# Graph network with relation messages, attention, selective scan and feed-forward

A Trainium2 kernel in raw Bass, and a series of changes to it. Each change is traced through the code, then its result is given.

The kernel handles 625 nodes with 256 features and 10000 edges, as `NT` = 5 tiles of `T` = 125 nodes and `ET` = 80 chunks of 125 edges. The vector engine builds one-hot matrices of the edge ends, the tensor engine accumulates the edge counts in `PS`, and the scalar and vector engines copy them to `CT`. For each of `R` = 16 relations the tensor engine fills PSUM banks 0 to 2 or 3 to 5 in turn, the scalar and vector engines gate slices 0 to 1 and 2 to 4 into `ystage`, and the sync engine stores the result to `table`. GpSimd then gathers edge rows, which the scalar and vector engines weight with `edgew` and split into high and low halves for the tensor engine to sum; attention, a 16-state scan and a feed-forward part follow. Every engine has its own instruction stream, and order between engines comes from named semaphores, with `link` making one engine wait for its own earlier instruction.

## The inputs

The reference program's inputs, by name, type and shape:

~~~text
x: float32 [625, 256]
src: int32 [10000]
dst: int32 [10000]
edge_type_16: int32 [10000]
edge_weight: float32 [10000]
edge_weight1: float32 [10000, 1]
node_vec: float32 [625]
L0_gnn_W0: float32 [512, 256]
L0_gnn_b0: float32 [256]
L0_gnn_W1: float32 [512, 256]
L0_gnn_b1: float32 [256]
L0_gnn_W2: float32 [512, 256]
L0_gnn_b2: float32 [256]
L0_gnn_Wf: float32 [1024, 256]
L0_gnn_bf: float32 [256]
L1_gnn_weight: float32 [16, 256, 256]
L1_gnn_gate_weight: float32 [16, 256, 1]
L2_gnn_Wp: float32 [128, 256]
L2_gnn_bp: float32 [128]
L2_gnn_W1: float32 [256, 128]
L2_gnn_b1: float32 [256]
L2_gnn_W2: float32 [256, 128]
L2_gnn_b2: float32 [256]
L3_gnn_gat_w: float32 [256, 256]
L3_gnn_gat_a_src: float32 [4, 64]
L3_gnn_gat_a_tgt: float32 [4, 64]
L3_gnn_gat_b: float32 [256]
L3_gnn_ln_local_g: float32 [256]
L3_gnn_ln_local_b: float32 [256]
L3_gnn_ln_global_g: float32 [256]
L3_gnn_ln_global_b: float32 [256]
L3_gnn_ln2_g: float32 [256]
L3_gnn_ln2_b: float32 [256]
L3_gnn_in_proj_w: float32 [512, 256]
L3_gnn_conv_w: float32 [256, 4]
L3_gnn_conv_b: float32 [256]
L3_gnn_x_proj_w: float32 [48, 256]
L3_gnn_dt_proj_w: float32 [256, 16]
L3_gnn_dt_proj_b: float32 [256]
L3_gnn_A_log: float32 [256, 16]
L3_gnn_D_param: float32 [256]
L3_gnn_out_proj_w: float32 [256, 256]
L3_gnn_wl: float32 [256, 256]
L3_gnn_wg: float32 [256, 256]
L3_gnn_ff1_w: float32 [512, 256]
L3_gnn_ff1_b: float32 [512]
L3_gnn_ff2_w: float32 [256, 512]
L3_gnn_ff2_b: float32 [256]
~~~

## The kernel

This version passes the check below. Parts that the changes do not touch are left out, as marked.

~~~python
from contextlib import ExitStack
import numpy as np
import concourse.bass as bass
from concourse import mybir
ALU = mybir.AluOpType
ACT = mybir.ActivationFunctionType
F32 = mybir.dt.float32
F16 = mybir.dt.float16
I32 = mybir.dt.int32
AX_X = mybir.AxisListType.X
ds = bass.ds
N = 625
T = 125
NT = N // T
E = 10000
ET = E // T
D = 256
C = D // 128
R = 16
Q = 128
NH, FH = 4, 64
NS = 16
RK = 16
DB = RK + 2 * NS
K4 = 4
EPS = 1e-5
BANK = 512
FAR = -1.0e30
PC = {}
# ... lines 30 to 34 left out
PCOLS = at
ROW = {name: i for i, name in enumerate(["bf", "b1", "b2", "gat_b", "a_src", "lnl_g", "lnl_b", "lng_g", "lng_b",
                                         "ln2_g", "ln2_b", "ff2_b"])}
NROW = len(ROW)
# ... lines 39 to 44 left out
W3COLS = at
def pieces(lo, hi):
    out = []
    while lo < hi:
        end = min(hi, (lo // BANK + 1) * BANK)
        out.append((lo, end))
        lo = end
    return out
def gnn_kernel(nc, x_in, edge_int, edge_flt, noise, pcols_in, rows_in, w0_in, w1_in, gw_in, w2_in, w3_in, dtw_in,
               out, table, table2):
    ctx = ExitStack()
    with ctx:
        def sb(name, shape, dt=F32):
            return ctx.enter_context(nc.sbuf_tensor(name, shape, dt))
        sems = {}
        def S(name):
            if name not in sems:
                sems[name] = ctx.enter_context(nc.semaphore(name))
            return sems[name]
        ident = sb("ident", [128, 128])
        ones = sb("ones", [128, 128])
        iota = sb("iota", [128, N], F16)
        pcol = sb("pcol", [128, 1])
        ncol = sb("ncol", [128, NT])
        edgei = sb("edgei", [T, 3, ET], I32)
        edgef = sb("edgef", [T, 3, ET])
        edgew = sb("edgew", [T, 2, ET])
        idxf = sb("idxf", [T, ET])
        idx = sb("idx", [T, ET], I32)
        x = sb("x", [T, NT, D])
        hn = sb("hn", [T, NT, D])
        CT = sb("CT", [T, NT, N])
        CTf = CT[:, :, :].rearrange("p s n -> p (s n)")
        pcols = sb("pcols", [128, PCOLS])
        rows = sb("rows", [128, NROW, D])
        key = sb("key", [T, NT])
        noise_sb = sb("noise_sb", [T, NT])
        deg = sb("deg", [T, NT])
        rank = sb("rank", [T, NT])
        rank2 = sb("rank2", [T, NT])
        st = sb("st", [T, NT, 6])
        mv = sb("mv", [T, NT, 2])
        ve = sb("ve", [T, NT])
        sd = sb("sd", [T, NT])
        rstd = sb("rstd", [T, NT])
        small = sb("small", [T, 64])
        dtw = sb("dtw", [RK, D])
        Aneg = sb("Aneg", [128, C, NS])
        half = sb("half", [128, 2])
        atgt = sb("atgt", [128, NH])
        A0 = sb("A0", [128, 25000])
        A1 = sb("A1", [128, 17025])
        PS = ctx.enter_context(nc.psum_tensor("PS", [128, 8 * BANK], F32))
        def a0(lo, n, rows_=128):
            return A0[0:rows_, lo:lo + n]
        def a1(lo, n, rows_=128):
            return A1[0:rows_, lo:lo + n]
        def cut(ap, k):
            return ap.rearrange("p (k n) -> p k n", k=k)
# ... lines 104 to 117 left out
        GR = 8
# ... lines 119 to 127 left out
        P = a0(0, 12500, T).rearrange("p (s h n) -> p s h n", s=NT, h=NH)
        V = a0(12500, 5000, T).rearrange("p (j h n) -> p j h n", j=2, h=NH)
# ... lines 130 to 142 left out
        PT = cut(a0(0, NT * N, T), NT)
# ... lines 144 to 168 left out
        def row(name):
            return rows[0:T, ROW[name]:ROW[name] + 1, :].to_broadcast([T, NT, D])
        def pc(name, c=0):
            return pcols[:, PC[name] + c:PC[name] + c + 1]
        def W(name, n):
            return w3[:, W3[name]:W3[name] + n]
        def nat(b, s):
            return PS[0:T, b * BANK + s * D:b * BANK + s * D + D]
        def nat_all(b):
            return PS[0:T, b * BANK:b * BANK + NT * D].rearrange("p (s n) -> p s n", s=NT)
        def tr(b, c, rows_=128):
            return PS[0:rows_, (b + 2 * c) * BANK:(b + 2 * c) * BANK + N]
        block = ctx.enter_context(nc.Block())
        @block.sync
        def _(sp):
            sp.dma_start(edgei[:, :, :], edge_int).then_inc(S("edges_in"), 16)
            sp.dma_start(x[:, :, :], x_in.rearrange("(s p) f -> p s f", p=T)).then_inc(S("x_in"), 16)
            sp.dma_start(edgew[:, :, :], edge_flt).then_inc(S("edgew_in"), 16)
            sp.dma_start(pcols[:, :], pcols_in).then_inc(S("params_in"), 16)
            sp.dma_start(a1(0, 5120), w0_in).then_inc(S("w0_in"), 16)
            sp.dma_start(rows[:, :, :], rows_in.partition_broadcast(128)).then_inc(S("rows_in"), 16)
            sp.dma_start(noise_sb[:, :], noise).then_inc(S("noise_in"), 16)
            sp.dma_start(dtw[:, :], dtw_in).then_inc(S("params_in"), 16)
            sp.wait_ge(S("l0_mm_done"), 1)
            sp.wait_ge(S("wd_ready"), 3)
            for r in range(4):
                sp.dma_start(wring[:, r], w1_in[:, r]).then_inc(S(f"wr_in{r}"), 16)
            sp.dma_start(gw, gw_in).then_inc(S("gw_in"), 16)
            sp.dma_start(w2, w2_in).then_inc(S("w2_in"), 16)
            sp.dma_start(w3, w3_in).then_inc(S("w3_in"), 16)
            def store_rows(r, j):
                sp.wait_ge(S("y_act"), r + 1)
                sp.wait_ge(S("y_dve"), r + 1)
                sp.dma_start(table[ds(r, 1)].rearrange("r (p s) n -> p (r s) n", s=NT),
                             ystage[:, j % 2]).then_inc(S(f"y_stored{j % 2}"), 16)
            with sp.Fori(0, R // 4 - 1) as i:
                for j in range(4):
                    store_rows(i * 4 + j, j)
                    sp.wait_ge(S("y_mm"), i * 4 + j + 1)
                    sp.dma_start(wring[:, j], w1_in[:, ds(i * 4 + j + 4, 1)].rearrange("p r c n -> p (r c) n")
                                 ).then_inc(S(f"wr_in{j}"), 16)
            for j in range(4):
                store_rows(R - 4 + j, j)
            for j in range(2):
                sp.wait_ge(S(f"y_stored{j}"), 16 * R // 2)
            sp.sem_inc(S("table_ready"), 1)
            sp.wait_ge(S("hpn_ready"), 1)
            sp.dma_start(table2.rearrange("(p s) n -> p s n", s=NT), hpn).then_inc(S("table2_in"), 16)
            sp.wait_ge(S("table2_in"), 16)
            sp.sem_inc(S("table2_ready"), 1)
            sp.wait_ge(S("out_ready"), 1)
            sp.dma_start(out.rearrange("(s p) f -> p s f", p=T), x[:, :, :]).then_inc(S("out_done"), 16)
            sp.wait_ge(S("out_done"), 16)
        @block.gpsimd
        def _(pool):
# ... lines 224 to 232 left out
            def gather(dst, src, index, base):
                for t in range(ET):
                    if base + t >= GR:
                        pool.wait_ge(S("lo_ready"), base + t - GR + 1)
                    pool.indirect_dma_start(dst[:, t % GR], None, src, bass.IndirectOffsetOnAxis(index[:, t:t + 1], 0)
                                            ).then_inc(S(f"gathered{t % GR}"), 16)
# ... lines 239 to 241 left out
            for n in range(NS):
                for c in range(C):
# ... lines 244 to 246 left out
                    if k >= 2:
                        pool.wait_ge(S("y_added"), k - 1)
                    pool.tensor_tensor(hc[:, c], hs[:, c], Cs[:, n % 2], ALU.mult).then_inc(S("hc_ready"), 1)
        @block.scalar
        def _(act):
            count = [0]
            def link(ins):
                count[0] += 1
                ins.then_inc(S("act_chain"), 1)
                act.wait_ge(S("act_chain"), count[0])
            def norm_sqrt(k):
                act.wait_ge(S("var_ready"), k)
                act.activation(sd[:, :], ve[:, :], ACT.Sqrt).then_inc(S("std_ready"), 1)
            norm_sqrt(1)
            act.wait_ge(S("tr_done"), 1)
            for c in range(C):
                act.activation(hTs[0][:, c], PS[:, 2 * c * BANK:2 * c * BANK + 640]
                               .rearrange("p (s n) -> p s n", s=NT)[:, :, 0:T], ACT.Relu).then_inc(S("hT_ready"), 1)
            act.wait_ge(S("ohs_used"), 4 + ET)
            act.activation(CTf[:, 0:4 * BANK], PS[0:T, 0:4 * BANK], ACT.Copy).then_inc(S("CT_act"), 1)
            for l in range(3):
                act.wait_ge(S("g_mm"), l + 1)
                act.activation(g, nat_all(0), ACT.Copy).then_inc(S("g_ready"), 1)
                for c in range(C):
                    act.wait_ge(S("pre_masked"), C * l + c + 1)
                    act.activation(hTs[l + 1][:, c], tmp[:, c], ACT.Relu).then_inc(S("hT_ready"), 1)
            def relu_transposed(k, dst):
                act.wait_ge(S("tr_done"), k)
                for c in range(C):
                    act.activation(dst[:, c], PS[:, 2 * c * BANK:2 * c * BANK + 640]
                                   .rearrange("p (s n) -> p s n", s=NT)[:, :, 0:T], ACT.Relu
                                   ).then_inc(S("hT_ready"), 1)
            norm_sqrt(2)
            relu_transposed(2, hT)
            act.wait_ge(S("gate_mm"), 1)
            act.activation(gate, PS[0:T, 6 * BANK:6 * BANK + NT * R].rearrange("p (s r) -> p s r", s=NT),
                           ACT.Sigmoid).then_inc(S("gate_ready"), 1)
            act.wait_ge(S("gate_ready"), 1)
            with act.Fori(0, R // 2) as i:
                for j in range(2):
                    r = i * 2 + j
                    act.wait_ge(S("y_mm"), r + 1)
                    act.wait_ge(S(f"y_stored{j}"), 16 * i)
                    for s in range(2):
                        last = act.activation(ystage[:, j, s], nat(3 * j, s), ACT.Copy,
                                              scale=gate[:, s, ds(r, 1)])
                    last.then_inc(S("y_act"), 1)
            def high_halves(base, width, wcol):
                with act.Fori(0, ET // GR) as i:
                    for j in range(GR):
                        t = i * GR + j
                        act.wait_ge(S(f"gathered{j}"), 16 * (base // GR + i + 1))
                        act.wait_ge(S("split_free"), base + t + 1)
                        act.activation(hilo[:, j % 4, 0, 0:width], gath[:, j, 0:width], ACT.Copy,
                                       scale=edgew[:, wcol, ds(t, 1)]).then_inc(S("hi_ready"), 1)
            act.wait_ge(S("edgew_in"), 16)
            high_halves(0, D, 1)
            norm_sqrt(3)
            relu_transposed(3, hT)
            act.wait_ge(S("q_mm"), 1)
            act.activation(qT, tr(0, 0), ACT.Relu, bias=pc("bp")).then_inc(S("qT_ready"), 1)
            act.wait_ge(S("qT_ready"), 1)
            act.activation(hpT, qT, ACT.Square).then_inc(S("hpT_ready"), 1)
            act.wait_ge(S("hpn_mm"), 1)
            act.activation(hpn, PS[0:T, 2 * BANK:2 * BANK + NT * Q].rearrange("p (s n) -> p s n", s=NT),
                           ACT.Copy).then_inc(S("hpn_ready"), 1)
            high_halves(ET, Q, 0)
            act.wait_ge(S("split_free"), 4 + 2 * ET)
# ... lines 315 to 317 left out
            act.wait_ge(S("proj_mm"), 1)
            act.activation(projn[:, :, :, 0:FH], nat_all(4).rearrange("p s (h f) -> p s h f", h=NH), ACT.Copy
                           ).then_inc(S("projn_ready"), 1)
            act.wait_ge(S("projT_mm"), 1)
            for c in range(C):
                act.activation(projT[:, c], tr(0, c), ACT.Copy).then_inc(S("projT_ready"), 1)
            act.wait_ge(S("stgt_mm"), 1)
            act.activation(stgt, PS[0:T, 0:NH * N].rearrange("p (h n) -> p h n", h=NH), ACT.Copy
# ... lines 326 to 343 left out
            keyB_ps = PS[0:T, 0:640].rearrange("p (s n) -> p s n", s=NT)[:, :, 0:T]
            act.activation(keyB.rearrange("p (s n) -> p s n", s=NT), keyB_ps, ACT.Copy).then_inc(S("keyB_ready"), 1)
            act.wait_ge(S("keyB_mm"), 2)
            act.activation(keyB.rearrange("p (s n) -> p s n", s=NT), keyB_ps, ACT.Copy).then_inc(S("keyB_ready"), 1)
            act.wait_ge(S("xs_mm"), 1)
            for c in range(C):
                act.activation(xsT[:, c], tr(4, c), ACT.Copy).then_inc(S("xsT_ready"), 1)
            act.wait_ge(S("xpad"), 1)
            act.wait_ge(S("in_mm"), 1)
            for c in range(C):
                act.activation(xcp[:, c, 3:3 + N], tr(0, c), ACT.Copy).then_inc(S("xcp_ready"), 1)
            for c in range(C):
                act.activation(zT[:, c], tr(4, c), ACT.Silu).then_inc(S("zT_ready"), 1)
            for c in range(C):
                act.wait_ge(S("conv_done"), c + 1)
                act.activation(xc[:, c], xc[:, c], ACT.Silu, bias=pc("conv_b", c)).then_inc(S("xc_ready"), 1)
            act.wait_ge(S("dbc_mm"), 1)
            act.activation(dbc, tr(0, 0, DB), ACT.Copy).then_inc(S("dbc_ready"), 1)
            act.wait_ge(S("sp_abs"), 1)
            act.activation(hs, dBx, ACT.Exp, scale=-1.0).then_inc(S("sp_exp"), 1)
            act.wait_ge(S("sp_w"), 1)
            act.activation(Cs, hc, ACT.Ln).then_inc(S("sp_ln"), 1)
            act.wait_ge(S("dt_ready"), 1)
            act.wait_ge(S("A_ready"), 1)
            for n in range(NS):
# ... lines 369 to 375 left out
                if n >= 2:
                    act.wait_ge(S("scanned"), C * (n - 1))
                act.activation(Bs[:, n % 2], tr(0, 0), ACT.Copy).then_inc(S("B_ready"), 1)
                act.wait_ge(S("C_mm"), n + 1)
                if n >= 2:
                    act.wait_ge(S("hc_ready"), C * (n - 1))
                act.activation(Cs[:, n % 2], tr(2, 0), ACT.Copy).then_inc(S("C_ready"), 1)
            act.wait_ge(S("yn_mm"), 1)
            act.activation(yn, nat_all(0), ACT.Copy).then_inc(S("yn_ready"), 1)
            norm_sqrt(6)
            for k, dst in ((5, hlT), (6, haT)):
# ... lines 387 to 398 left out
            for m in range(2 * C):
                act.wait_ge(S("ff1_mm"), m + 1)
                act.activation(f1T[:, m], tr(0, m), ACT.Relu, bias=pc("ff1_b", m)).then_inc(S("f1_ready"), 1)
            norm_sqrt(7)
        @block.tensor
        def _(pe):
            mm = pe.matmul
            def transposes(src, k):
                for c in range(C):
                    for s in range(NT):
                        last = pe.transpose(PS[:, 2 * c * BANK + 128 * s:2 * c * BANK + 128 * s + T],
                                            src[:, s, 128 * c:128 * c + 128], ident[0:T, 0:T])
                last.then_inc(S("tr_done"), 1)
            def wide(out_at, rows_, ops, last_sem=None):
                for lo, hi in pieces(out_at, out_at + N):
                    for i, (l, r) in enumerate(ops):
                        last = mm(PS[0:rows_, lo:hi], l, r[:, lo - out_at:hi - out_at],
                                  start=i == 0, stop=i == len(ops) - 1)
                return last
# ... lines 418 to 421 left out
            def count_edges(t, j, first):
                pe.wait_ge(S("onehots"), 2 * (t + 1))
                banks = set()
                for s in range(NT):
                    for lo, hi in pieces(s * N, s * N + N):
                        fresh = first and lo // BANK not in banks
                        banks.add(lo // BANK)
                        last = mm(PS[0:T, lo:hi], ohs[:, j, s * T:s * T + T],
                                  ohd[:, ds(t * N + lo - s * N, hi - lo)],
                                  start=fresh, stop=False, skip_group_check=True)
                return last
# ... lines 433 to 435 left out
            with pe.Fori(1, ET // 4) as i:
                for j in range(4):
                    count_edges(i * 4 + j, j, False).then_inc(S("ohs_used"), 1)
            pe.wait_ge(S("CT_act"), 1)
            pe.wait_ge(S("CT_dve"), 1)
            pe.wait_ge(S("ones_ready"), 1)
            wide(0, 128, [(ones[0:T, :], CT[:, s]) for s in range(NT)]).then_inc(S("cnt_mm"), 1)
            pe.wait_ge(S("w0_in"), 16)
            pe.wait_ge(S("cnt_used"), 1)
# ... lines 445 to 461 left out
            for s in range(NT):
                for k in range(4 * C):
                    last = mm(nat(0, s), hTs[k // C][:, k % C, s * T:s * T + T], wf[:, k],
                              start=k == 0, stop=k == 4 * C - 1)
            last.then_inc(S("l0_mm_done"), 1)
# ... lines 467 to 470 left out
            def spread(c, s):
                return hT[:, c].rearrange("p (n s) -> p s n", s=NT)[:, s]
            for s in range(NT):
                for c in range(C):
                    last = mm(PS[0:T, 6 * BANK + s * R:6 * BANK + s * R + R], spread(c, s), gw[:, c],
                              start=c == 0, stop=c == C - 1)
            last.then_inc(S("gate_mm"), 1)
            def relation(i, j, first):
                pe.wait_ge(S(f"wr_in{j}"), 16 * (i + 1))
                if not first:
                    pe.wait_ge(S("y_act"), i * 4 + j - 1)
                    pe.wait_ge(S("y_dve"), i * 4 + j - 1)
                for s in range(NT):
                    for c in range(C):
                        last = mm(nat(3 * (j % 2), s), spread(c, s), wring[:, j, c], start=c == 0, stop=c == C - 1)
                last.then_inc(S("y_mm"), 1)
            for j in range(4):
                relation(0, j, j < 2)
            with pe.Fori(1, R // 4) as i:
                for j in range(4):
                    relation(i, j, False)
            pe.wait_ge(S("y_act"), R)
            pe.wait_ge(S("y_dve"), R)
            def add_messages(t, j, first):
                pe.wait_ge(S("hi_ready"), t + 1)
                pe.wait_ge(S("lo_ready"), t + 1)
                for d in range(NT):
                    for k in range(2):
                        last = mm(nat(0, d), ohd[:, ds(t * N + d * T, T)], hilo[:, j, k],
                                  start=first and k == 0 and d % 2 == 0, stop=False, skip_group_check=True)
                return last
            pe.sem_inc(S("split_free"), 4)
# ... lines 503 to 517 left out
            def add_squares(t, j, first):
                pe.wait_ge(S("hi_ready"), ET + t + 1)
                pe.wait_ge(S("lo_ready"), ET + t + 1)
                for lo, hi in pieces(0, N):
                    for k in range(2):
                        last = mm(PS[:, lo:hi], hilo[:, j, k, 0:Q], ohd[:, ds(t * N + lo, hi - lo)],
                                  start=first and k == 0, stop=False, skip_group_check=True)
                return last
# ... lines 526 to 531 left out
            for s in range(NT):
                mm(nat(2, s), qT[:, s * T:s * T + T], w2[:, 256:512], start=True, stop=False)
                last = mm(nat(2, s), aggT[:, s * T:s * T + T], w2[:, 512:768], start=False, stop=True)
            last.then_inc(S("l2_mm"), 1)
            pe.wait_ge(S("w3_in"), 16)
# ... lines 537 to 540 left out
            for s in range(NT):
                for c in range(C):
                    last = mm(nat(4, s), hT[:, c, s * T:s * T + T], gatw[:, c], start=c == 0, stop=c == C - 1)
            last.then_inc(S("proj_mm"), 1)
            for m in range(C):
                last = wide(2 * m * BANK, 128, [(gatw[:, c, 128 * m:128 * m + 128], hT[:, c]) for c in range(C)])
            last.then_inc(S("projT_mm"), 1)
            pe.wait_ge(S("projT_ready"), 2)
            pe.wait_ge(S("projn_ready"), 1)
            pe.wait_ge(S("atgt_ready"), 1)
            for h in range(NH):
                a = atgt[:, h:h + 1].to_broadcast([128, T])
                for lo, hi in pieces(h * N, h * N + N):
                    last = mm(PS[0:T, lo:hi], a, projT[:, h // 2, lo - h * N:hi - h * N],
                              start=True, stop=True)
            last.then_inc(S("stgt_mm"), 1)
            pe.wait_ge(S("mx_ready"), 1)
            pe.transpose(PS[0:T, 7 * BANK:7 * BANK + T], m1.to_broadcast([T, T]), ident[0:T, 0:T]
                         ).then_inc(S("mxT"), 1)
            pe.wait_ge(S("p_ready"), NT)
            for d in range(NT):
                for h in range(NH):
                    for s in range(NT):
                        last = mm(PS[0:T, d * BANK + h * 65:d * BANK + h * 65 + 65], P[:, s, h, d * T:d * T + T],
                                  projn[:, s, h], start=s == 0, stop=s == NT - 1)
            last.then_inc(S("att_mm"), 1)
            pe.wait_ge(S("att_used"), 1)
            def along_columns(col):
                for s in range(NT):
                    last = pe.transpose(PS[0:T, s * 128:s * 128 + T], col[:, s:s + 1].to_broadcast([T, T]),
                                        ident[0:T, 0:T])
                last.then_inc(S("keyB_mm"), 1)
# ... lines 573 to 594 left out
            def add_states(n):
                for c in range(C):
                    pe.wait_ge(S("hc_ready"), C * n + c + 1)
                    for lo, hi in pieces(0, N):
                        last = mm(tr(4, c)[:, lo:hi], ident[:, :], hc[:, c, lo:hi],
                                  start=n == 0, stop=n == NS - 1, skip_group_check=True)
                    last.then_inc(S("y_added"), 1)
            for n in range(NS):
                for k, (name, first) in enumerate((("B", RK), ("C", RK + NS))):
                    if n:
                        pe.wait_ge(S(f"{name}_ready"), n)
                    pick = ident[0:DB, first + n:first + n + 1].to_broadcast([DB, 128])
                    wide(2 * k * BANK, 128, [(pick, dbc)]).then_inc(S(f"{name}_mm"), 1)
                if n:
                    add_states(n - 1)
# ... lines 610 to 646 left out
            for s in range(NT):
                for k in range(2 * C):
                    last = mm(nat(0, s), f1T[:, k, s * T:s * T + T], w2_[:, k], start=k == 0, stop=k == 2 * C - 1)
            last.then_inc(S("ff2_mm"), 1)
        @block.vector
        def _(dve):
            count = [0]
            def link(ins):
                count[0] += 1
                ins.then_inc(S("dve_chain"), 1)
                dve.wait_ge(S("dve_chain"), count[0])
            def norm(src, dst, k):
                for s in range(NT):
                    last = dve.bn_stats(st[:, s], src[:, s])
                link(last)
                for s in range(NT):
                    last = dve.bn_aggr(mv[:, s], st[:, s])
                link(last)
                dve.tensor_scalar(ve[:, :], mv[:, :, 1], EPS, None, ALU.add).then_inc(S("var_ready"), 1)
                dve.wait_ge(S("std_ready"), k)
                link(dve.reciprocal(rstd[:, :], sd[:, :]))
                for s in range(NT):
                    last = dve.tensor_scalar(dst[:, s], src[:, s], mv[:, s, 0:1], rstd[:, s:s + 1],
                                             ALU.subtract, ALU.mult)
                return last
            dve.wait_ge(S("iota_ready"), 3)
            dve.tensor_scalar(ident[:, :], iota[:, 0:128], pcol[:, 0:1], None, ALU.is_equal
                              ).then_inc(S("ident_ready"), 1)
            dve.wait_ge(S("edges_in"), 16)
            link(dve.tensor_copy(edgef[:, :, :], edgei[:, :, :]))
            dve.wait_ge(S("x_in"), 16)
            norm(x, hn, 1).then_inc(S("hn_ready"), 1)
            link(dve.tensor_scalar(idxf[:, :], edgef[:, 2], float(N), None, ALU.mult))
            link(dve.tensor_tensor(idxf[:, :], idxf[:, :], edgef[:, 0], ALU.add))
            dve.tensor_copy(idx[:, :], idxf[:, :]).then_inc(S("idx_ready"), 1)
            with dve.Fori(0, ET // 4) as i:
                for j in range(4):
                    t = i * 4 + j
                    dve.tensor_scalar(ohd[:, ds(t * N, N)], iota[0:T, :], edgef[:, 1, ds(t, 1)], None, ALU.is_equal
                                      ).then_inc(S("onehots"), 1)
                    dve.wait_ge(S("ohs_used"), t + 1)
                    dve.tensor_scalar(ohs[:, j], iota[0:T, :], edgef[:, 0, ds(t, 1)], None, ALU.is_equal
                                      ).then_inc(S("onehots"), 1)
            dve.wait_ge(S("w0_in"), 16)
            for l in range(3):
                dve.tensor_tensor(wl0[l][:, 0:2], wl0[l][:, 0:2], wl0[l][:, 2:4], ALU.subtract
                                  ).then_inc(S("wd_ready"), 1)
            dve.wait_ge(S("ohs_used"), 4 + ET)
            dve.tensor_copy(CTf[:, 4 * BANK:], PS[0:T, 4 * BANK:NT * N]).then_inc(S("CT_dve"), 1)
            dve.wait_ge(S("cnt_mm"), 1)
            link(dve.tensor_scalar(rcB, tr(0, 0), 1.0, None, ALU.max))
            dve.tensor_scalar(zB, tr(0, 0), 1.0, None, ALU.min).then_inc(S("cnt_used"), 1)
            link(dve.reciprocal(rcB, rcB))
            dve.wait_ge(S("CT_dve"), 1)
            dve.tensor_tensor(CTn, CT[:, :, :], A1[0:T, 12650:12650 + N].rearrange("p (s n) -> p s n", s=1)
                              .to_broadcast([T, NT, N]), ALU.mult).then_inc(S("CTn_ready"), 1)
            link(dve.tensor_reduce(deg[:, :], CT[:, :, :], AX_X, ALU.add))
            dve.wait_ge(S("noise_in"), 16)
            link(dve.tensor_tensor(key[:, :], deg[:, :], noise_sb[:, :], ALU.add))
            dve.wait_ge(S("rows_in"), 16)
            link(dve.tensor_tensor(x[:, :, :], x[:, :, :], row("bf"), ALU.add))
            dve.wait_ge(S("params_in"), 32)
            dve.tensor_scalar(half[:, 0:1], pcol[:, :], float(FH), None, ALU.is_lt)
            link(dve.tensor_scalar(half[:, 1:2], pcol[:, :], float(FH), None, ALU.is_ge))
            for c in range(C):
                last = dve.tensor_scalar(atgt[:, 2 * c:2 * c + 2], half[:, :], pc("a_tgt", c), None, ALU.mult)
            last.then_inc(S("atgt_ready"), 1)
            for l in range(3):
                for c in range(C):
                    dve.wait_ge(S("pre_mm"), C * l + c + 1)
                    if l:
                        dve.wait_ge(S("hT_ready"), C * l + c + 1)
                    dve.scalar_tensor_tensor(tmp[:, c], tr(3, c), pc(f"b{l}", c), zB, ALU.add, ALU.mult
                                             ).then_inc(S("pre_masked"), 1)
            dve.wait_ge(S("l0_mm_done"), 1)
            link(dve.tensor_tensor(x[:, :, :], x[:, :, :], nat_all(0), ALU.add))
            norm(x, hn, 2).then_inc(S("hn_ready"), 1)
            dve.wait_ge(S("gate_ready"), 1)
            with dve.Fori(0, R // 2) as i:
                for j in range(2):
                    r = i * 2 + j
                    dve.wait_ge(S("y_mm"), r + 1)
                    dve.wait_ge(S(f"y_stored{j}"), 16 * i)
                    dve.tensor_tensor(ystage[:, j, 2:5], nat_all(3 * j)[:, 2:5],
                                      gate[:, 2:5, ds(r, 1)].to_broadcast([T, 3, D]), ALU.mult
                                      ).then_inc(S("y_dve"), 1)
            def low_halves(base, width, wcol):
                with dve.Fori(0, ET // GR) as i:
                    for j in range(GR):
                        t = i * GR + j
                        dve.wait_ge(S("hi_ready"), base + t + 1)
                        dve.scalar_tensor_tensor(hilo[:, j % 4, 1, 0:width], gath[:, j, 0:width],
                                                 edgew[:, wcol, ds(t, 1)], hilo[:, j % 4, 0, 0:width],
                                                 ALU.mult, ALU.subtract).then_inc(S("lo_ready"), 1)
            dve.wait_ge(S("edgew_in"), 16)
            low_halves(0, D, 1)
            dve.wait_ge(S("split_free"), 4 + ET)
            link(dve.scalar_tensor_tensor(x[:, :, :], nat_all(0), 0.0, x[:, :, :], ALU.max, ALU.add))
            norm(x, hn, 3).then_inc(S("hn_ready"), 1)
            low_halves(ET, Q, 0)
            link(dve.tensor_tensor(x[:, :, :], x[:, :, :], row("b1"), ALU.add))
            link(dve.tensor_tensor(x[:, :, :], x[:, :, :], row("b2"), ALU.add))
            dve.wait_ge(S("l2_mm"), 1)
            link(dve.tensor_tensor(x[:, :, :], x[:, :, :], nat_all(2), ALU.add))
            link(norm(x, hn, 4))
            dve.tensor_scalar(hn[:, :, :], hn[:, :, :], 0.0, None, ALU.max).then_inc(S("hn_ready"), 1)
            dve.memset(projn[:, :, :, FH:FH + 1], 1.0).then_inc(S("projn_one"), 1)
            dve.tensor_scalar(far, CT[:, :, :], 0.0, FAR, ALU.is_equal, ALU.mult).then_inc(S("far_ready"), 1)
            dve.wait_ge(S("projn_ready"), 1)
            sa4 = sa.rearrange("p s (h f) -> p s h f", h=NH)
            asrc = rows[0:T, ROW["a_src"]:ROW["a_src"] + 1, :].to_broadcast([T, NT, D]) \
                .rearrange("p s (h f) -> p s h f", h=NH)
            link(dve.tensor_tensor(sa4, projn[:, :, :, 0:FH], asrc, ALU.mult))
            dve.tensor_reduce(ssrc, sa4, AX_X, ALU.add).then_inc(S("ssrc_ready"), 1)
            dve.wait_ge(S("far_ready"), 1)
# ... lines 762 to 790 left out
            link(dve.tensor_tensor(sa, sa, row("gat_b"), ALU.add))
            dve.tensor_scalar(sb_, sa, 0.0, None, ALU.min).then_inc(S("elu_in"), 1)
            link(dve.tensor_scalar(sa, sa, 0.0, None, ALU.max))
            dve.wait_ge(S("elu_exp"), 1)
# ... lines 795 to 815 left out
            for c in range(C):
                dve.wait_ge(S("xcp_ready"), c + 1)
                link(dve.tensor_scalar(xc[:, c], xcp[:, c, 0:N], pc("conv_w", K4 * c), None, ALU.mult))
                for k in range(1, K4):
                    last = dve.scalar_tensor_tensor(xc[:, c], xcp[:, c, k:k + N], pc("conv_w", K4 * c + k), xc[:, c],
                                                    ALU.mult, ALU.add)
                    if k < K4 - 1:
                        link(last)
                last.then_inc(S("conv_done"), 1)
            dve.wait_ge(S("A_exp"), 1)
            dve.tensor_scalar(Aneg[:, :, :], Aneg[:, :, :], -1.0, None, ALU.mult).then_inc(S("A_ready"), 1)
            dve.wait_ge(S("dt_mm"), 1)
            for c in range(C):
                last = dve.tensor_scalar(dtx[:, c], tr(4, c), pc("dt_b", c), None, ALU.add)
            link(last)
            dve.scalar_tensor_tensor(dBx, dtx, -1.0, dtx, ALU.mult, ALU.max).then_inc(S("sp_abs"), 1)
            link(dve.tensor_scalar(dt, dtx, 0.0, None, ALU.max))
            dve.wait_ge(S("sp_exp"), 1)
            dve.tensor_scalar(hc, hs, 1.0, None, ALU.add).then_inc(S("sp_w"), 1)
            dve.wait_ge(S("sp_w"), 1)
            link(dve.scalar_tensor_tensor(dBx, hc, -1.0, hs, ALU.add, ALU.subtract))
            dve.wait_ge(S("sp_ln"), 1)
            link(dve.tensor_tensor(Cs, Cs, dBx, ALU.subtract))
            link(dve.tensor_tensor(dt, dt, Cs, ALU.add))
            dve.tensor_tensor(dtx, dt, xc, ALU.mult).then_inc(S("dt_ready"), 1)
            dve.wait_ge(S("dt_ready"), 1)
            for n in range(NS):
                dve.wait_ge(S("B_ready"), n + 1)
                for c in range(C):
                    last = dve.tensor_tensor(dBx[:, c], dtx[:, c], Bs[:, n % 2], ALU.mult)
                link(last)
                for c in range(C):
                    k = C * n + c
                    dve.wait_ge(S("dA_ready"), k + 1)
                    if n:
                        dve.wait_ge(S("hc_ready"), k - C + 1)
                    dve.tensor_tensor_scan(hs[:, c], dA[:, n % 2, c], dBx[:, c], 0.0, ALU.mult, ALU.add
                                           ).then_inc(S("scanned"), 1)
                dve.wait_ge(S("scanned"), C * (n + 1))
            dve.wait_ge(S("y_added"), C * NS)
            for c in range(C):
                last = dve.scalar_tensor_tensor(xc[:, c], xc[:, c], pc("D", c), tr(4, c), ALU.mult, ALU.add)
            link(last)
            dve.tensor_tensor(xc, xc, zT, ALU.mult).then_inc(S("yT_ready"), 1)
            dve.wait_ge(S("back_mm"), 1)
            link(dve.tensor_tensor(sa, hn[:, :, :], nat_all(4), ALU.add))
# ... lines 862 to 877 left out
def kernel(x, src, dst, edge_type_16, edge_weight, edge_weight1, node_vec, L1_gnn_weight, L1_gnn_gate_weight, **w):
# ... lines 879 to 881 left out
    def edges(a):
        return np.asarray(a).reshape(ET, T).T
    def chunks(a):
        a = np.asarray(a)
        return a.reshape(-1, 128, a.shape[1]).transpose(1, 0, 2).reshape(128, -1)
    def vec(name):
        return f[name].reshape(-1, 128).T
# ... lines 889 to 912 left out
    args = [nc.dram_tensor("in_" + name, a.shape, mybir.dt.from_np(a.dtype), kind="ExternalInput").ap()
            for name, a in arrays.items()]
    out = nc.dram_tensor("out_x", (N, D), F32, kind="ExternalOutput").ap()
    table = nc.dram_tensor("table", (R, N, D), F32, kind="Internal").ap()
    table2 = nc.dram_tensor("table2", (N, Q), F32, kind="Internal").ap()
# ... lines 918 to 920 left out
~~~

## The check

Each version is built for the chip and then run in the instruction-level simulator with its race detector on. The run must end, and the outputs must be finite and agree with the reference within bounds. A version can fail by a data race (a PSUM bank conflict among them), a semaphore race, a deadlock, NaN or inf, wrong values, a read of memory that it has not written, or a refusal by the build. The simulator fills memory that was never written with NaN and refuses most reads of bytes that still belong to an earlier tile.

## Change 1, to the kernel above

~~~diff
--- before.py
+++ after.py
@@ -299,7 +299,6 @@
                         act.wait_ge(S("split_free"), base + t + 1)
                         act.activation(hilo[:, j % 4, 0, 0:width], gath[:, j, 0:width], ACT.Copy,
                                        scale=edgew[:, wcol, ds(t, 1)]).then_inc(S("hi_ready"), 1)
-            act.wait_ge(S("edgew_in"), 16)
             high_halves(0, D, 1)
             norm_sqrt(3)
             relu_transposed(3, hT)
~~~

The change removes the scalar engine's wait on `edgew_in` before `high_halves(0, D, 1)`, leaving the vector engine's own wait in place. Two things are to be checked: whether some other wait on the scalar engine's path orders the DMA into `edgew` before `high_halves` first reads it as `scale`, and whether the `edgew` reads in `low_halves` remain ordered after that DMA.

`sp.dma_start(edgew[:, :, :], edge_flt)` writes 125 partitions. The Trainium skill, page "DMA: Bandwidth & Descriptors", says that a sync-queue DMA uses the lowest-numbered k engines, where k is the largest number up to 16 that divides the slowest dimension of both sides, and that an engine's semaphore increment lands only after all its earlier writes. With 125, k is at most 5. The later stores from `ystage[:, j % 2]` to `table` have 125 on both sides, so they use engines 0 to 4.

The scalar engine runs `act.wait_ge(S(f"y_stored{j}"), 16 * i)` in the relation loop. At `i` = 1, `j` = 0 the 16 comes from relation 0's store alone, since relation 2's store needs this engine's third `y_act`. All five increments have landed, and the `edgew` bytes before them. `high_halves` comes later on the same queue.

The vector engine keeps `dve.wait_ge(S("edgew_in"), 16)`, the full count of the one DMA, ahead of both `low_halves` calls. That wait also leaves the increment of `edgew_in` waited for before the program ends.

Verdict: it passes the check.

Result: the version passed the check.

## Change 2, to the kernel above

~~~diff
--- before.py
+++ after.py
@@ -738,7 +738,6 @@
                         dve.scalar_tensor_tensor(hilo[:, j % 4, 1, 0:width], gath[:, j, 0:width],
                                                  edgew[:, wcol, ds(t, 1)], hilo[:, j % 4, 0, 0:width],
                                                  ALU.mult, ALU.subtract).then_inc(S("lo_ready"), 1)
-            dve.wait_ge(S("edgew_in"), 16)
             low_halves(0, D, 1)
             dve.wait_ge(S("split_free"), 4 + ET)
             link(dve.scalar_tensor_tensor(x[:, :, :], nat_all(0), 0.0, x[:, :, :], ALU.max, ALU.add))
~~~

The change removes the vector engine's wait on `edgew_in` before `low_halves(0, D, 1)`, leaving the scalar engine's own wait in place. Two things are to be checked: whether the `hi_ready` wait in each step of `low_halves` carries the completion of the DMA into `edgew`, and whether the second call, `low_halves(ET, Q, 0)`, reads its column of `edgew` under the same ordering.

One DMA adds 16 to `edgew_in`, and the scalar engine still runs `act.wait_ge(S("edgew_in"), 16)` before `high_halves(0, D, 1)`. The printed increments of `hi_ready` are those of `high_halves`, one per activation, and each fires when its activation completes. Step `t` of `low_halves` runs `dve.wait_ge(S("hi_ready"), base + t + 1)` before its instruction reads `edgew`. Step 0 needs 1, which only the first activation after the `edgew_in` wait can supply. The DMA's completion therefore reaches the vector engine through `hi_ready`.

A call makes 10 trips of `GR` = 8, so 80 steps and 80 increments. With `base` = 80 the second call needs counts 81 to 160. These come from `high_halves(ET, Q, 0)`, which stands behind the same `edgew_in` wait on the scalar queue. Both columns of `edgew` were written by the one DMA, so column 0 is complete whenever column 1 is.

The scalar engine's wait also leaves the 16 on `edgew_in` waited for on the core.

Verdict: it passes the check.

Result: the version passed the check.

## Change 3, on top of change 2

~~~diff
--- before.py
+++ after.py
@@ -90,8 +90,6 @@
         small = sb("small", [T, 64])
         dtw = sb("dtw", [RK, D])
         Aneg = sb("Aneg", [128, C, NS])
-        half = sb("half", [128, 2])
-        atgt = sb("atgt", [128, NH])
         A0 = sb("A0", [128, 25000])
         A1 = sb("A1", [128, 17025])
         PS = ctx.enter_context(nc.psum_tensor("PS", [128, 8 * BANK], F32))
@@ -197,8 +195,7 @@
             sp.dma_start(w2, w2_in).then_inc(S("w2_in"), 16)
             sp.dma_start(w3, w3_in).then_inc(S("w3_in"), 16)
             def store_rows(r, j):
-                sp.wait_ge(S("y_act"), r + 1)
-                sp.wait_ge(S("y_dve"), r + 1)
+                sp.wait_ge(S("y_staged"), 2 * (r + 1))
                 sp.dma_start(table[ds(r, 1)].rearrange("r (p s) n -> p (r s) n", s=NT),
                              ystage[:, j % 2]).then_inc(S(f"y_stored{j % 2}"), 16)
             with sp.Fori(0, R // 4 - 1) as i:
@@ -290,7 +287,7 @@
                     for s in range(2):
                         last = act.activation(ystage[:, j, s], nat(3 * j, s), ACT.Copy,
                                               scale=gate[:, s, ds(r, 1)])
-                    last.then_inc(S("y_act"), 1)
+                    last.then_inc(S("y_staged"), 1)
             def high_halves(base, width, wcol):
                 with act.Fori(0, ET // GR) as i:
                     for j in range(GR):
@@ -299,7 +296,6 @@
                         act.wait_ge(S("split_free"), base + t + 1)
                         act.activation(hilo[:, j % 4, 0, 0:width], gath[:, j, 0:width], ACT.Copy,
                                        scale=edgew[:, wcol, ds(t, 1)]).then_inc(S("hi_ready"), 1)
-            act.wait_ge(S("edgew_in"), 16)
             high_halves(0, D, 1)
             norm_sqrt(3)
             relu_transposed(3, hT)
@@ -478,8 +474,7 @@
             def relation(i, j, first):
                 pe.wait_ge(S(f"wr_in{j}"), 16 * (i + 1))
                 if not first:
-                    pe.wait_ge(S("y_act"), i * 4 + j - 1)
-                    pe.wait_ge(S("y_dve"), i * 4 + j - 1)
+                    pe.wait_ge(S("y_staged"), 2 * (i * 4 + j - 1))
                 for s in range(NT):
                     for c in range(C):
                         last = mm(nat(3 * (j % 2), s), spread(c, s), wring[:, j, c], start=c == 0, stop=c == C - 1)
@@ -489,8 +484,7 @@
             with pe.Fori(1, R // 4) as i:
                 for j in range(4):
                     relation(i, j, False)
-            pe.wait_ge(S("y_act"), R)
-            pe.wait_ge(S("y_dve"), R)
+            pe.wait_ge(S("y_staged"), 2 * R)
             def add_messages(t, j, first):
                 pe.wait_ge(S("hi_ready"), t + 1)
                 pe.wait_ge(S("lo_ready"), t + 1)
@@ -547,11 +541,11 @@
             last.then_inc(S("projT_mm"), 1)
             pe.wait_ge(S("projT_ready"), 2)
             pe.wait_ge(S("projn_ready"), 1)
-            pe.wait_ge(S("atgt_ready"), 1)
             for h in range(NH):
-                a = atgt[:, h:h + 1].to_broadcast([128, T])
+                p0 = FH * (h % 2)
+                a = pcols[p0:p0 + FH, PC["a_tgt"] + h // 2:PC["a_tgt"] + h // 2 + 1].to_broadcast([FH, T])
                 for lo, hi in pieces(h * N, h * N + N):
-                    last = mm(PS[0:T, lo:hi], a, projT[:, h // 2, lo - h * N:hi - h * N],
+                    last = mm(PS[0:T, lo:hi], a, projT[p0:p0 + FH, h // 2, lo - h * N:hi - h * N],
                               start=True, stop=True)
             last.then_inc(S("stgt_mm"), 1)
             pe.wait_ge(S("mx_ready"), 1)
@@ -706,11 +700,6 @@
             dve.wait_ge(S("rows_in"), 16)
             link(dve.tensor_tensor(x[:, :, :], x[:, :, :], row("bf"), ALU.add))
             dve.wait_ge(S("params_in"), 32)
-            dve.tensor_scalar(half[:, 0:1], pcol[:, :], float(FH), None, ALU.is_lt)
-            link(dve.tensor_scalar(half[:, 1:2], pcol[:, :], float(FH), None, ALU.is_ge))
-            for c in range(C):
-                last = dve.tensor_scalar(atgt[:, 2 * c:2 * c + 2], half[:, :], pc("a_tgt", c), None, ALU.mult)
-            last.then_inc(S("atgt_ready"), 1)
             for l in range(3):
                 for c in range(C):
                     dve.wait_ge(S("pre_mm"), C * l + c + 1)
@@ -729,7 +718,7 @@
                     dve.wait_ge(S(f"y_stored{j}"), 16 * i)
                     dve.tensor_tensor(ystage[:, j, 2:5], nat_all(3 * j)[:, 2:5],
                                       gate[:, 2:5, ds(r, 1)].to_broadcast([T, 3, D]), ALU.mult
-                                      ).then_inc(S("y_dve"), 1)
+                                      ).then_inc(S("y_staged"), 1)
             def low_halves(base, width, wcol):
                 with dve.Fori(0, ET // GR) as i:
                     for j in range(GR):
~~~

The change merges `y_act` and `y_dve` into `y_staged`, drops the scalar engine's `edgew_in` wait, and replaces `half` and `atgt` with 64-partition slices of `pcols` and `projT`. Two things are to be checked: whether each `y_staged` threshold implies that both engines have finished that relation, and whether some remaining wait orders the DMA into `edgew` before `high_halves` reads it.

`store_rows(0, 0)` waits for `y_staged` to reach 2. The scalar and vector engines each add 1 per relation. For relations 0 and 1 each needs only `y_mm` at 1 and 2 and `y_stored` at 0, and the tensor engine runs both with `first` true. Neither engine waits for the other.

The count of 2 can thus be made of two scalar increments, two vector increments, or one of each. If each has added one, the vector engine's increment for relation 1 takes the count from 2 to 3 with nothing ordering it after the sync engine's wait, so that wait can be met by either update. If the scalar engine has added both, the store sends `ystage[:, 0]` while slices 2 to 4 may be unwritten. `relation(0, 2)` also waits for 2, and may overwrite banks still being read. The threshold does not imply both engines.

For `edgew`, the version it starts from has no vector wait, and the scalar wait goes too, so no printed wait on `edgew_in` remains. The load's bytes are still ordered by the `y_stored` waits, since the stores use every DMA engine that the load uses. Its increment is left unwaited for, a fault that shows only when the program ends, long after the first store's wait.

Verdict: it fails with a semaphore race.

Result: the version failed with a semaphore race.

~~~text
SemaphoreRace: DVE (I-3245) increments semaphore 116:y_staged from 2 to 3 and is not ordered after SP (I-3919)'s wait for it >= 2, which can be met by Activation (I-994) (incremented it to 2) and also by this update: on hardware the wait may pass after either.
~~~

## Change 4, on top of change 2

~~~diff
--- before.py
+++ after.py
@@ -299,7 +299,6 @@
                         act.wait_ge(S("split_free"), base + t + 1)
                         act.activation(hilo[:, j % 4, 0, 0:width], gath[:, j, 0:width], ACT.Copy,
                                        scale=edgew[:, wcol, ds(t, 1)]).then_inc(S("hi_ready"), 1)
-            act.wait_ge(S("edgew_in"), 16)
             high_halves(0, D, 1)
             norm_sqrt(3)
             relu_transposed(3, hT)
~~~

The change removes the scalar engine's wait on `edgew_in` before `high_halves(0, D, 1)`, in a version whose vector engine no longer has that wait either. Two things are to be checked: whether a remaining wait orders the DMA into `edgew` before `high_halves` reads it as `scale`, and whether `hi_ready` passes that ordering on to the `edgew` reads in `low_halves`.

The DMA into `edgew` covers 125 partitions, so it uses at most five DMA engines, 0 to 4. The later `ystage` stores, also 125 on both sides, use the same five, and an engine's semaphore increment lands only after its earlier writes. The scalar engine waits on `y_stored0` and `y_stored1` in the relation loop, before `high_halves`. The bytes of `edgew` are therefore in place at its first read.

Each activation of `high_halves` adds 1 to `hi_ready`, and step `t` of `low_halves` waits for `base + t + 1`. The vector engine's reads inherit the order, so both places hold for the data.

The semaphore itself is a third place. The DMA adds 16 to `edgew_in`. The version it starts from had one printed wait on that name, and the deleted line is it. A wait on `y_stored` is no wait for this increment, so for the check the program ends with no engine ordered after it: a semaphore race. Only the check's rule is broken here; on a chip the five increments land before those of the stores, and the data read is right.

Verdict: it fails with a semaphore race.

Result: the version failed with a semaphore race.

~~~text
SemaphoreRace: The program ends on core 0 but no engine of the core is ordered after these semaphore increments. Wait for each on core 0 before the program ends (a plain Pool drain also waits for Pool's own DMAs):
  semaphore $102 edgew_in: SP (I-54) (incremented it to 16)
~~~

## Change 5, to the kernel above

This one passes the check and is taken as given; a later change starts from it.

~~~diff
--- before.py
+++ after.py
@@ -197,8 +197,8 @@
             sp.dma_start(w2, w2_in).then_inc(S("w2_in"), 16)
             sp.dma_start(w3, w3_in).then_inc(S("w3_in"), 16)
             def store_rows(r, j):
-                sp.wait_ge(S("y_act"), r + 1)
-                sp.wait_ge(S("y_dve"), r + 1)
+                sp.wait_ge(S("y_act"), (r + 1))
+                sp.wait_ge(S("y_dve"), (r + 1))
                 sp.dma_start(table[ds(r, 1)].rearrange("r (p s) n -> p (r s) n", s=NT),
                              ystage[:, j % 2]).then_inc(S(f"y_stored{j % 2}"), 16)
             with sp.Fori(0, R // 4 - 1) as i:
~~~

## Change 6, on top of change 5

~~~diff
--- before.py
+++ after.py
@@ -299,7 +299,6 @@
                         act.wait_ge(S("split_free"), base + t + 1)
                         act.activation(hilo[:, j % 4, 0, 0:width], gath[:, j, 0:width], ACT.Copy,
                                        scale=edgew[:, wcol, ds(t, 1)]).then_inc(S("hi_ready"), 1)
-            act.wait_ge(S("edgew_in"), 16)
             high_halves(0, D, 1)
             norm_sqrt(3)
             relu_transposed(3, hT)
~~~

The change removes the scalar engine's wait on `edgew_in` ahead of `high_halves(0, D, 1)`; the vector engine's wait ahead of `low_halves(0, D, 1)` stays. Two things are to be checked: whether the scalar engine's first read of `edgew` is ordered after its DMA by another wait, and whether the later call `high_halves(ET, Q, 0)` has that ordering for column 0.

The scalar engine reads `edgew` first in step 0 of `high_halves(0, D, 1)`. On its queue the relation loop stands ahead, with `act.wait_ge(S(f"y_stored{j}"), 16 * i)`. At `i` = 1, `j` = 0 that wait needs the whole store of relation 0, because relation 2's store waits for a third `y_act` not yet given. The Trainium skill, page "DMA: Bandwidth & Descriptors", says a DMA from the sync queue takes the lowest-numbered engines, their number the largest up to 16 that divides the slowest dimension of both sides, and that an engine's increment lands after all its earlier writes. Both this store and the load of `edgew` have 125 partitions, so the store's engines 0 to 4 include every engine of the load. The load was issued earlier, so its bytes are in place.

`high_halves(ET, Q, 0)` reads column 0. The same DMA wrote all of `[T, 2, ET]`, and the call comes later on the same queue, so it has the same order.

The 16 on `edgew_in` is still waited for by the vector engine, ahead of `low_halves(0, D, 1)`.

Verdict: it passes the check.

Result: the version passed the check.

## Change 7, on top of change 6

~~~diff
--- before.py
+++ after.py
@@ -74,7 +74,6 @@
         x = sb("x", [T, NT, D])
         hn = sb("hn", [T, NT, D])
         CT = sb("CT", [T, NT, N])
-        CTf = CT[:, :, :].rearrange("p s n -> p (s n)")
         pcols = sb("pcols", [128, PCOLS])
         rows = sb("rows", [128, NROW, D])
         key = sb("key", [T, NT])
@@ -90,8 +89,6 @@
         small = sb("small", [T, 64])
         dtw = sb("dtw", [RK, D])
         Aneg = sb("Aneg", [128, C, NS])
-        half = sb("half", [128, 2])
-        atgt = sb("atgt", [128, NH])
         A0 = sb("A0", [128, 25000])
         A1 = sb("A1", [128, 17025])
         PS = ctx.enter_context(nc.psum_tensor("PS", [128, 8 * BANK], F32))
@@ -197,8 +194,7 @@
             sp.dma_start(w2, w2_in).then_inc(S("w2_in"), 16)
             sp.dma_start(w3, w3_in).then_inc(S("w3_in"), 16)
             def store_rows(r, j):
-                sp.wait_ge(S("y_act"), (r + 1))
-                sp.wait_ge(S("y_dve"), (r + 1))
+                sp.wait_ge(S("y_staged"), 2 * (r + 1))
                 sp.dma_start(table[ds(r, 1)].rearrange("r (p s) n -> p (r s) n", s=NT),
                              ystage[:, j % 2]).then_inc(S(f"y_stored{j % 2}"), 16)
             with sp.Fori(0, R // 4 - 1) as i:
@@ -263,7 +259,8 @@
                 act.activation(hTs[0][:, c], PS[:, 2 * c * BANK:2 * c * BANK + 640]
                                .rearrange("p (s n) -> p s n", s=NT)[:, :, 0:T], ACT.Relu).then_inc(S("hT_ready"), 1)
             act.wait_ge(S("ohs_used"), 4 + ET)
-            act.activation(CTf[:, 0:4 * BANK], PS[0:T, 0:4 * BANK], ACT.Copy).then_inc(S("CT_act"), 1)
+            act.activation(CT[:, 0:3, :], PS[0:T, 0:3 * N].rearrange("p (s n) -> p s n", s=3), ACT.Copy
+                           ).then_inc(S("CT_act"), 1)
             for l in range(3):
                 act.wait_ge(S("g_mm"), l + 1)
                 act.activation(g, nat_all(0), ACT.Copy).then_inc(S("g_ready"), 1)
@@ -290,7 +287,7 @@
                     for s in range(2):
                         last = act.activation(ystage[:, j, s], nat(3 * j, s), ACT.Copy,
                                               scale=gate[:, s, ds(r, 1)])
-                    last.then_inc(S("y_act"), 1)
+                    last.then_inc(S("y_staged"), 1)
             def high_halves(base, width, wcol):
                 with act.Fori(0, ET // GR) as i:
                     for j in range(GR):
@@ -477,8 +474,7 @@
             def relation(i, j, first):
                 pe.wait_ge(S(f"wr_in{j}"), 16 * (i + 1))
                 if not first:
-                    pe.wait_ge(S("y_act"), i * 4 + j - 1)
-                    pe.wait_ge(S("y_dve"), i * 4 + j - 1)
+                    pe.wait_ge(S("y_staged"), 2 * (i * 4 + j - 1))
                 for s in range(NT):
                     for c in range(C):
                         last = mm(nat(3 * (j % 2), s), spread(c, s), wring[:, j, c], start=c == 0, stop=c == C - 1)
@@ -488,8 +484,7 @@
             with pe.Fori(1, R // 4) as i:
                 for j in range(4):
                     relation(i, j, False)
-            pe.wait_ge(S("y_act"), R)
-            pe.wait_ge(S("y_dve"), R)
+            pe.wait_ge(S("y_staged"), 2 * R)
             def add_messages(t, j, first):
                 pe.wait_ge(S("hi_ready"), t + 1)
                 pe.wait_ge(S("lo_ready"), t + 1)
@@ -546,11 +541,11 @@
             last.then_inc(S("projT_mm"), 1)
             pe.wait_ge(S("projT_ready"), 2)
             pe.wait_ge(S("projn_ready"), 1)
-            pe.wait_ge(S("atgt_ready"), 1)
             for h in range(NH):
-                a = atgt[:, h:h + 1].to_broadcast([128, T])
+                p0 = FH * (h % 2)
+                a = pcols[p0:p0 + FH, PC["a_tgt"] + h // 2:PC["a_tgt"] + h // 2 + 1].to_broadcast([FH, T])
                 for lo, hi in pieces(h * N, h * N + N):
-                    last = mm(PS[0:T, lo:hi], a, projT[:, h // 2, lo - h * N:hi - h * N],
+                    last = mm(PS[0:T, lo:hi], a, projT[p0:p0 + FH, h // 2, lo - h * N:hi - h * N],
                               start=True, stop=True)
             last.then_inc(S("stgt_mm"), 1)
             pe.wait_ge(S("mx_ready"), 1)
@@ -691,7 +686,8 @@
                 dve.tensor_tensor(wl0[l][:, 0:2], wl0[l][:, 0:2], wl0[l][:, 2:4], ALU.subtract
                                   ).then_inc(S("wd_ready"), 1)
             dve.wait_ge(S("ohs_used"), 4 + ET)
-            dve.tensor_copy(CTf[:, 4 * BANK:], PS[0:T, 4 * BANK:NT * N]).then_inc(S("CT_dve"), 1)
+            dve.tensor_copy(CT[:, 3:5, :], PS[0:T, 3 * N:5 * N].rearrange("p (s n) -> p s n", s=2)
+                            ).then_inc(S("CT_dve"), 1)
             dve.wait_ge(S("cnt_mm"), 1)
             link(dve.tensor_scalar(rcB, tr(0, 0), 1.0, None, ALU.max))
             dve.tensor_scalar(zB, tr(0, 0), 1.0, None, ALU.min).then_inc(S("cnt_used"), 1)
@@ -705,11 +701,6 @@
             dve.wait_ge(S("rows_in"), 16)
             link(dve.tensor_tensor(x[:, :, :], x[:, :, :], row("bf"), ALU.add))
             dve.wait_ge(S("params_in"), 32)
-            dve.tensor_scalar(half[:, 0:1], pcol[:, :], float(FH), None, ALU.is_lt)
-            link(dve.tensor_scalar(half[:, 1:2], pcol[:, :], float(FH), None, ALU.is_ge))
-            for c in range(C):
-                last = dve.tensor_scalar(atgt[:, 2 * c:2 * c + 2], half[:, :], pc("a_tgt", c), None, ALU.mult)
-            last.then_inc(S("atgt_ready"), 1)
             for l in range(3):
                 for c in range(C):
                     dve.wait_ge(S("pre_mm"), C * l + c + 1)
@@ -728,7 +719,7 @@
                     dve.wait_ge(S(f"y_stored{j}"), 16 * i)
                     dve.tensor_tensor(ystage[:, j, 2:5], nat_all(3 * j)[:, 2:5],
                                       gate[:, 2:5, ds(r, 1)].to_broadcast([T, 3, D]), ALU.mult
-                                      ).then_inc(S("y_dve"), 1)
+                                      ).then_inc(S("y_staged"), 1)
             def low_halves(base, width, wcol):
                 with dve.Fori(0, ET // GR) as i:
                     for j in range(GR):
@@ -737,7 +728,6 @@
                         dve.scalar_tensor_tensor(hilo[:, j % 4, 1, 0:width], gath[:, j, 0:width],
                                                  edgew[:, wcol, ds(t, 1)], hilo[:, j % 4, 0, 0:width],
                                                  ALU.mult, ALU.subtract).then_inc(S("lo_ready"), 1)
-            dve.wait_ge(S("edgew_in"), 16)
             low_halves(0, D, 1)
             dve.wait_ge(S("split_free"), 4 + ET)
             link(dve.scalar_tensor_tensor(x[:, :, :], nat_all(0), 0.0, x[:, :, :], ALU.max, ALU.add))
~~~

The change merges `y_act` and `y_dve` into `y_staged`, splits the `CT` copies at `3 * N`, replaces `atgt` with 64-partition operands, and drops the vector engine's `edgew_in` wait. Two things are to be checked: whether each `y_staged` threshold implies that both engines have finished that relation, and whether the two `CT` copies may run together given the `PS` banks each reads.

`store_rows(0, 0)` waits for `y_staged` at 2. The scalar and vector engines add 1 each per relation without waiting for each other, so two scalar increments can meet it while the vector engine's share of relation 0 is missing. The threshold fails to cover both engines. The dropped vector wait also leaves `edgew_in` with no printed wait, a fault that shows only at the program's end. Both come after the `CT` copies, which stand ahead of the relation loop on both queues.

A bank holds 512 columns, and `3 * N` = 1875 = 3 × 512 + 339. The scalar copy reads columns 0 to 1874, banks 0 to 3. The vector copy reads 1875 to 3124, banks 3 to 6. Each waits only for `ohs_used` at `4 + ET` = 84, and neither waits for the other's `CT_act` or `CT_dve`.

Both can therefore read bank 3 on partitions 0 to 124 at once. The Trainium skill, page "PSUM — Partial Sum Buffer", says two engines on one bank and quadrant collide, reads included and even at disjoint columns, and that the reads return wrong data.

Verdict: it fails with a data race.

Result: the version failed with a data race.

~~~text
PsumBankConflict: PSUM bank conflict (core 0): Activation READ(PS) and the earlier DVE READ(PS) both use PSUM bank 3, partitions 0-31, and nothing orders them: the earlier instruction is DVE instruction #186 and engine Activation is only synchronized with DVE instructions through #182. Two engines may not access one 2048-byte PSUM bank within the same 32-partition quadrant at the same time, reads included and whether or not their bytes overlap (here partitions 0-124 on DVE and 0-124 on Activation): the bank is one single-ported RAM per partition and the hardware does not arbitrate. On trn2 the NEFF runs to completion and NRT reports TRAINIUM_NC_ERROR_TYPE_PSUM_COLLISION (NRT_EXEC_COMPLETED_WITH_ERR, code 1004), a colliding read can return corrupted data and a colliding Activation or DVE write is mostly dropped; measured for every pairing of a PE write, an Activation read or write and a DVE read or write in one block, clean across quadrants and across banks. Order the two with a semaphore wait, or put them on different banks. (neuron-cc's scheduler fences such pairs, in a pass concourse does not run; Tile serializes the accesses to each PSUM bank.)
[cut]
~~~

## Change 8, to the kernel above

~~~diff
--- before.py
+++ after.py
@@ -665,6 +665,10 @@
                 dve.tensor_scalar(ve[:, :], mv[:, :, 1], EPS, None, ALU.add).then_inc(S("var_ready"), 1)
                 dve.wait_ge(S("std_ready"), k)
                 link(dve.reciprocal(rstd[:, :], sd[:, :]))
+                link(dve.tensor_tensor(sd[:, :], rstd[:, :], rstd[:, :], ALU.mult))
+                link(dve.tensor_tensor(sd[:, :], sd[:, :], ve[:, :], ALU.mult))
+                link(dve.tensor_scalar(sd[:, :], sd[:, :], -0.5, 1.5, ALU.mult, ALU.add))
+                link(dve.tensor_tensor(rstd[:, :], rstd[:, :], sd[:, :], ALU.mult))
                 for s in range(NT):
                     last = dve.tensor_scalar(dst[:, s], src[:, s], mv[:, s, 0:1], rstd[:, s:s + 1],
                                              ALU.subtract, ALU.mult)
@@ -835,6 +839,7 @@
             dve.wait_ge(S("sp_w"), 1)
             link(dve.scalar_tensor_tensor(dBx, hc, -1.0, hs, ALU.add, ALU.subtract))
             dve.wait_ge(S("sp_ln"), 1)
+            link(dve.scalar_tensor_tensor(Cs, hc, 1.0, Cs, ALU.not_equal, ALU.mult))
             link(dve.tensor_tensor(Cs, Cs, dBx, ALU.subtract))
             link(dve.tensor_tensor(dt, dt, Cs, ALU.add))
             dve.tensor_tensor(dtx, dt, xc, ALU.mult).then_inc(S("dt_ready"), 1)
~~~

The change adds a Newton step on `rstd` to `norm`, with `sd` as scratch, and multiplies `Cs` by `hc != 1.0` before the softplus correction. Two things are to be checked: whether the new uses of `sd` and `ve` are ordered against the scalar engine's `Sqrt` in every `norm`, and whether `hc` and `Cs` hold the intended values when the mask is applied.

In `norm` the vector engine writes `ve` and increments `var_ready`; the scalar engine's `Sqrt` reads `ve`, writes `sd` and increments `std_ready`. The vector engine waits for `std_ready` at `k`, so that `Sqrt` is finished and `ve` is complete. The reciprocal's `link` ends its read of `sd` before the first new instruction overwrites it, and each of the four new instructions is linked. The next `Sqrt` waits for `var_ready` at `k + 1`, which the vector engine raises only after those links. The step computes `rstd * (1.5 - 0.5 * rstd * rstd * ve)`, a Newton step towards `1/sqrt(ve)`.

`hc` holds `1 + hs` and its write is waited for by `sp_w`. `Cs` holds `Ln` of `hc` and is complete at `sp_ln`. The mask gives 1 or 0 and multiplies `Cs` in place, linked before the subtraction. Where `hc` is exactly 1.0, `Cs` becomes 0 and `dBx` is `-hs`, so the difference is `hs`, the leading term of `ln(1 + hs)`. The scalar engine rewrites `Cs` only after `dt_ready`.

Verdict: it passes the check.

Result: the version passed the check.

## Change 9, on top of change 8

~~~diff
--- before.py
+++ after.py
@@ -839,7 +839,6 @@
             dve.wait_ge(S("sp_w"), 1)
             link(dve.scalar_tensor_tensor(dBx, hc, -1.0, hs, ALU.add, ALU.subtract))
             dve.wait_ge(S("sp_ln"), 1)
-            link(dve.scalar_tensor_tensor(Cs, hc, 1.0, Cs, ALU.not_equal, ALU.mult))
             link(dve.tensor_tensor(Cs, Cs, dBx, ALU.subtract))
             link(dve.tensor_tensor(dt, dt, Cs, ALU.add))
             dve.tensor_tensor(dtx, dt, xc, ALU.mult).then_inc(S("dt_ready"), 1)
~~~

The change removes the instruction that multiplies `Cs` by `hc != 1.0`, so the `Ln` result goes straight to the subtraction of `dBx`. Two things are to be checked: whether `Cs` minus `dBx` stays accurate enough for `dt` where `hc` rounds to 1.0, and whether the subtraction is still ordered after the writes of `Cs` and `dBx` by `sp_ln` and `dve_chain`.

`hc` is `1 + hs` rounded to fp32, with `hs` between 0 and 1. `dBx` is `(hc - 1) - hs`, which is the rounding error made in forming `hc`. `Ln` of `hc` minus that error gives `ln(1 + hs)` up to a term of the size of the error times `hs`. Where `hc` rounds to 1.0, `dBx` is `-hs`; the logarithm of 1.0 is 0, so up to the error of the engine's `Ln` the difference is `hs`, below 1e-7. The removed mask multiplied by 1 everywhere else and by 0 only where the exact logarithm is 0. `dt` therefore changes by no more than the error of `Ln` at 1.0, and the kernel at the top passes without the mask.

The instruction that writes `dBx` is inside `link`, so the vector engine waits on `dve_chain` for it. `dve.wait_ge(S("sp_ln"), 1)` then waits for the scalar engine's `Ln` into `Cs`, and the subtraction comes directly after. `link` counts at build time, so dropping one call drops its increment and its wait together and the later counts match. The subtraction is linked too, before `dt` is updated from `Cs`.

Verdict: it passes the check.

Result: the version passed the check.
